# A change to a kernel

A Trainium2 kernel in Tile for eight cores. Each change is traced through the code before it is run; then its result is given, and at the end why.

## The inputs

From the reference program:

~~~python
kernel_name = 'mk_flamingo_gated_d1_seqx_r8_33a254'
~~~

The reference program's inputs, by name, type and shape, before any split over the cores:

~~~text
x: bfloat16 [16, 128, 256]
ctx_2048: bfloat16 [16, 128, 256]
g_xattn: bfloat16 [1]
g_ffn: bfloat16 [1]
L0_xattn_ssm_kernel: bfloat16 [16, 256]
L0_xattn_D: bfloat16 [16]
L0_ffn_Wg: bfloat16 [256, 8]
L0_ffn_W1: bfloat16 [8, 256, 352]
L0_ffn_W3: bfloat16 [8, 256, 352]
L0_ffn_W2: bfloat16 [8, 352, 256]
L0_ffn_sw1: bfloat16 [256, 352]
L0_ffn_sw3: bfloat16 [256, 352]
L0_ffn_sw2: bfloat16 [352, 256]
~~~

## The kernel

This version passes the check below.

~~~python
import numpy as np
import ml_dtypes
from concourse import mybir, bass
G = [list(range(8))]
BF = mybir.dt.bfloat16
HF = mybir.dt.float16
F32 = mybir.dt.float32
F32R = mybir.dt.float32r
U16 = mybir.dt.uint16
U32 = mybir.dt.uint32
ALU = mybir.AluOpType
ACT = mybir.ActivationFunctionType
AX = mybir.AxisListType
ET = mybir.EngineType
EPS = 1e-5
EIGHT = ("core_a", "core_b", "hbm")
def input_shard_spec():
    return {
        "x": (None, EIGHT, None),
        "ctx_2048": (None, EIGHT, None),
        "L0_xattn_ssm_kernel": (EIGHT, None),
        "L0_xattn_D": (EIGHT,),
        "L0_ffn_W1": (EIGHT, None, None),
        "L0_ffn_W3": (EIGHT, None, None),
        "L0_ffn_W2": (EIGHT, None, None),
    }
def kernel(tc, ins, outs):
    nc = tc.nc
    out = outs[0]
    X, C = ins["x"], ins["ctx_2048"]
    V, A, P, T, S = nc.vector, nc.scalar, nc.gpsimd, nc.tensor, nc.sync
    p = np.arange(128)
    b_, j_ = p // 8, p % 8
    before = (b_[:, None] < b_[None, :]).astype(np.float32)
    same = (b_[:, None] == b_[None, :]).astype(np.float32)
    within = same * (j_[:, None] < j_[None, :])
    bfc = np.concatenate([before, same, within - same], 1)
    iok = np.broadcast_to(np.repeat(np.arange(1, 257), 16)[None, :], (128, 4096))
    slot_base = np.broadcast_to((256.0 * np.arange(8) + 1)[None, :, None], (128, 8, 2)).reshape(128, 16)
    reset = np.ones((128, 8, 16), np.float32)
    reset[:, :, 0] = 0
    iotap = 128.0 * np.arange(16)[None, :] + p[:, None] + 1.0
    f32c = np.concatenate([iotap, slot_base, reset.reshape(128, 128)], 1).astype(np.float32)
    c_bf = nc.inline_tensor(bfc.astype(ml_dtypes.bfloat16), name="c_bf")
    c_iok = nc.inline_tensor(iok[0:1].astype(np.float16), name="c_iok")
    c_f = nc.inline_tensor(f32c, name="c_f")
    with (
        tc.sbuf_pool(name="sb", bufs=1) as sb,
        tc.sbuf_pool(name="zp", bufs=4) as zp,
        tc.sbuf_pool(name="slp", bufs=8) as slp,
        tc.psum_pool(name="pst", bufs=2) as pst,
        tc.manual_schedule(engines={ET.PE, ET.DVE, ET.Activation, ET.Pool, ET.SP}),
    ):
        psy_cm = tc.psum_pool(name="psy", bufs=3)
        psy = psy_cm.__enter__()
        def tile(shape, dt, name):
            return sb.tile(shape, dt, name=name)
        kpad = tile([1, 384], BF, "kpad")
        cc_t = tile([128, 2, 256], BF, "cc_t")
        xx_t = tile([128, 2, 256], BF, "xx_t")
        D_bf = tile([128, 2], BF, "D_bf")
        g_bf = tile([128, 2], BF, "g_bf")
        toep = tile([128, 2, 256], BF, "toep")
        K = ins["L0_xattn_ssm_kernel"]
        onesf = tile([128, 128], F32, "onesf")
        warm = tile([128, 512], BF, "warm")
        V.memset(warm[:], 1.0)
        V.memset(kpad[:, 0:128], 0.0)
        k1 = K[1:2, :]
        S.dma_start(out=toep[:, 1, :], in_=bass.AP(k1.tensor, k1.offset - 127, [[1, 128], [1, 256]]))
        S.dma_start(out=xx_t[:, 1, :], in_=X[:, 8:16, :])
        S.dma_start(out=cc_t[:, 1, :], in_=C[:, 8:16, :])
        S.dma_start(out=kpad[:, 128:384], in_=K[0:1, :])
        S.dma_start(out=D_bf[:], in_=ins["L0_xattn_D"][:].unsqueeze(0).broadcast_to([128, 2]))
        S.dma_start(out=g_bf[:, 0:1], in_=ins["g_xattn"][:].unsqueeze(0).broadcast_to([128, 1]))
        S.dma_start(out=cc_t[:, 0, :], in_=C[:, 0:8, :])
        S.dma_start(out=xx_t[:, 0, :], in_=X[:, 0:8, :])
        pre = tile([1, 8], F32, "pre")
        V.memset(onesf[:], 1.0)
        A.activation(pre[:], onesf[0:1, 0:8], ACT.Exp)
        kb = kpad[:, 128:384]
        S.dma_start(out=toep[:, 0, :], in_=bass.AP(kb.tensor, kb.offset - 127, [list(kb.ap[0]), [1, 128], [1, 256]]))
        S.dma_start(out=g_bf[:, 1:2], in_=ins["g_ffn"][:].unsqueeze(0).broadcast_to([128, 1]))
        wg = tile([128, 2, 8], BF, "wg")
        S.dma_start(out=wg[:], in_=ins["L0_ffn_Wg"].rearrange("(c p) e -> p c e", p=128))
        cbf = tile([128, 384], BF, "cbf")
        S.dma_start(out=cbf[:], in_=c_bf[:, :])
        bef, sam, wms = cbf[:, 0:128], cbf[:, 128:256], cbf[:, 256:384]
        cf = tile([128, 160], F32, "cf")
        S.dma_start(out=cf[:], in_=c_f[:, :])
        iotap_t, slotb, rst = cf[:, 0:16], cf[:, 16:32].rearrange("p (e h) -> p e h", e=8), cf[:, 32:160]
        def wload(w1, w3, w2, nm):
            a = tile([128, 2, 352], BF, nm + "1")
            b = tile([128, 2, 352], BF, nm + "3")
            c = tile([128, 3, 256], BF, nm + "2")
            S.dma_start(out=a[:], in_=w1.rearrange("(c p) f -> p c f", p=128))
            S.dma_start(out=b[:], in_=w3.rearrange("(c p) f -> p c f", p=128))
            S.dma_start(out=c[:, 0:2, :], in_=w2[0:256, :].rearrange("(c p) f -> p c f", p=128))
            S.dma_start(out=c[0:96, 2, :], in_=w2[256:352, :])
            return a, b, c
        sw = wload(ins["L0_ffn_sw1"][:, :], ins["L0_ffn_sw3"][:, :], ins["L0_ffn_sw2"][:, :], "s")
        iok_t = tile([128, 256, 16], HF, "iok_t")
        S.dma_start(out=iok_t[:].rearrange("p s k -> p (s k)"), in_=c_iok[0:1, :].broadcast_to([128, 4096]))
        ew = wload(ins["L0_ffn_W1"][0], ins["L0_ffn_W3"][0], ins["L0_ffn_W2"][0], "e")
        xn = tile([128, 2, 256], BF, "xn")
        xn_all = tile([128, 8, 2, 256], BF, "xn_all")
        msk = tile([128, 2, 8], BF, "msk")
        msk_all = tile([128, 8, 2, 8], BF, "msk_all")
        oe = tile([128, 2, 256], BF, "oe")
        oe_all = [tile([128, 8, 128], BF, f"oe_all{i}") for i in range(4)]
        fin = [tile([128, n], BF, f"fin{i}") for i, n in enumerate((128, 128, 128, 128))]
        fin_all = [tile([128, 8, 256], BF, f"fin_all{h}") for h in range(2)]
        I_bf = tile([128, 128], BF, "I_bf")
        I_f = tile([128, 128], F32, "I_f")
        J_bf = tile([128, 128], BF, "J_bf")
        up = tile([128, 128], BF, "up")
        mhalf = tile([128, 2], F32, "mhalf")
        i8 = tile([128, 8], U32, "i8")
        ctr = tile([128, 2, 128], BF, "ctr")
        ones_h = tile([128, 128], HF, "ones_h")
        def select(t, pattern, base, mult, op, init, fill):
            V.memset(t[:], init)
            P.affine_select(out=t[:], in_=t[:], pattern=pattern, base=base, channel_multiplier=mult, compare_op=op, fill=fill)
        select(I_bf, [[-1, 128]], 0, 1, ALU.not_equal, 0.0, 1.0)
        select(up, [[1, 128]], -127, 1, ALU.is_ge, 1.0, 0.0)
        select(J_bf, [[1, 128]], -127, 1, ALU.not_equal, 0.0, 1.0)
        select(I_f, [[-1, 128]], 0, 1, ALU.not_equal, 0.0, 1.0)
        P.memset(mhalf[:], -0.5)
        P.iota(i8[:], pattern=[[1, 8]], base=0, channel_multiplier=0)
        P.memset(ctr[:], -1.0 / 256)
        P.affine_select(out=ctr[:, 0, :], in_=ctr[:, 0, :], pattern=[[-1, 128]], base=0, channel_multiplier=1,
                        compare_op=ALU.not_equal, fill=255.0 / 256)
        P.memset(ones_h[:], 1.0)
        pid = V.partition_id()
        dump = [None]
        def heat(n, cols=256):
            for _ in range(n):
                T.matmul(dump[0][:, 0:cols], warm[:, 0:128], warm[:, 0:cols], start=True, stop=True)
        def new_dump(pool, tag):
            dump[0] = pool.tile([128, 512], F32, name="dump", tag=tag)
        new_dump(psy, "y")
        H = (1, 0)
        cx = [tile([128, 2, 16, 12], BF, f"cx{h}") for h in range(2)]
        ch = [tile([128, 2, 16, 8], BF, f"ch{h}") for h in range(2)]
        cl = [tile([128, 2, 16, 8], BF, f"cl{h}") for h in range(2)]
        qx = [tile([128, 2, 16, 16], F32, f"qx{h}") for h in range(2)]
        def c_transposes(h):
            pt = pst.tile([128, 2, 128], BF, name="pt", tag="pt")
            for lc in range(2):
                T.transpose(pt[:, lc, :], cc_t[:, h, lc * 128:lc * 128 + 128], I_bf[:])
            s = pt[:].rearrange("p c (b j) -> p (c b) j", j=8)
            d = cx[h][:].rearrange("p c b k -> p (c b) k")
            A.copy(d[:, :, 4:12], s)
            A.copy(d[:, :, 0:4], s[:, :, 4:8])
        def c_split(h):
            c = cx[h][:].rearrange("p c b k -> p (c b) k")[:, :, 4:12]
            f = lambda t: t[:].rearrange("p c b j -> p (c b) j")
            V.tensor_scalar(out=f(ch[h]).bitcast(U16), in0=c.bitcast(U16), scalar1=0xFFF0, scalar2=None, op0=ALU.bitwise_and)
            V.tensor_tensor(out=f(cl[h]), in0=c, in1=f(ch[h]), op=ALU.subtract)
        kvt = [[[tile([128, 784], F32R, f"kv{h}{lc}{u}") for u in range(2)] for lc in range(2)] for h in range(2)]
        def kv(engs, h, lc, u):
            c = cx[h][:, lc]
            o = kvt[h][lc][u]
            c4 = c[:, :, 4:12]
            s = (ch if u == 0 else cl)[h][:, lc]
            def win(off, step, n):
                return bass.AP(c4.tensor, c4.offset + off, [list(c4.ap[0]), [step, n], [12, 16], [1, 8]])
            if engs[0]:
                engs[0].tensor_tensor(out=o[:, 0:256].rearrange("p (s b i) -> p s b i", s=2, b=16), in0=win(0, -4, 2),
                                      in1=s.unsqueeze(1).broadcast_to([128, 2, 16, 8]), op=ALU.mult)
            if engs[1]:
                engs[1].tensor_tensor(out=o[:, 256:784].rearrange("p (d b i) -> p d b i", d=3, b=16)[:, :, :, 0:8], in0=win(-1, -1, 3),
                                      in1=s.unsqueeze(1).broadcast_to([128, 3, 16, 8]), op=ALU.mult)
        def dup(h, lc, u):
            o = kvt[h][lc][u][:, 256:784].rearrange("p (g i) -> p g i", i=11)
            A.copy(o[:, :, 8:11], o[:, :, 0:3])
        tt = tile([128, 2, 256], F32R, "tt")
        tl = tile([128, 2, 128], F32R, "tl")
        tm = tile([128, 2, 128], BF, "tm")
        DI = tile([128, 2, 128], BF, "DI")
        tg = tile([128, 2], F32, "tg")
        qs = tile([128, 2, 6], F32, "qs")
        qmv = tile([128, 2, 2], F32, "qmv")
        qve = tile([128, 2], F32, "qve")
        qrs = tile([128, 2], F32, "qrs")
        qn = tile([128, 2, 256], F32, "qn")
        def toep_mask(h):
            V.tensor_tensor(out=tm[:, h, :], in0=toep[:, h, 0:128], in1=up[:], op=ALU.mult)
        def toep_mm(h, tp, part):
            if part == 0:
                T.matmul(tp[:, 128:256], J_bf[:], toep[:, h, 128:256], start=True, stop=True)
                T.matmul(tp[:, 0:128], J_bf[:], tm[:, h, :], start=True, stop=False)
            else:
                T.matmul(tp[:, 0:128], I_bf[:], DI[:, h, :], start=False, stop=True)
                A.copy(tt[:, h, :], tp[:])
        def toep_lo(h, tp):
            V.tensor_tensor(out=tl[:, h, :], in0=tp[:, 0:128], in1=tt[:, h, 0:128].bitcast(F32), op=ALU.subtract)
        def qstats(h):
            V.bn_aggr(qmv[:, h, :], qs[:, h, :])
            V.tensor_scalar(out=qve[:, h:h + 1], in0=qmv[:, h, 1:2], scalar1=EPS, scalar2=None, op0=ALU.add)
            P.tensor_tensor(out=qrs[:, h:h + 1], in0=qve[:, h:h + 1], in1=mhalf[:, 0:1], op=ALU.pow)
        def qnorm(h):
            V.tensor_scalar(out=qrs[:, h:h + 1], in0=qrs[:, h:h + 1], scalar1=tg[:, 0:1], scalar2=None, op0=ALU.mult)
            V.tensor_scalar(out=qn[:, h, :], in0=xx_t[:, h, :], scalar1=qmv[:, h, 0:1], scalar2=qrs[:, h:h + 1], op0=ALU.subtract, op1=ALU.mult)
        def q_transposes(h):
            pt = pst.tile([128, 2, 128], F32, name="ptq", tag="pt")
            for lc in range(2):
                T.transpose(pt[:, lc, :], qn[:, h, lc * 128:lc * 128 + 128], I_f[:])
            d = qx[h][:].rearrange("p c b k -> p (c b) k")
            s = pt[:].rearrange("p c (b j) -> p (c b) j", j=8)
            A.copy(d[:, :, 4:12], s)
            d0, s4 = d[:, :, 0:4], s[:, :, 4:8]
            A.copy(bass.AP(d0.tensor, d0.offset, [list(d0.ap[0]), [16, 32], [12, 2], [1, 4]]),
                   bass.AP(s4.tensor, s4.offset, [list(s4.ap[0]), [8, 32], [-4, 2], [1, 4]]))
        def conv_passes(h, lc):
            m, s, l = tt[:, h, 0:128], tt[:, h, 128:256], tl[:, h, :]
            if lc == 0:
                return [(m, kvt[h][0][0]), (l, kvt[h][0][0]), (m, kvt[h][0][1])]
            return [(s, kvt[h][0][0]), (s, kvt[h][0][1]), (m, kvt[h][1][0]), (l, kvt[h][1][0]), (m, kvt[h][1][1])]
        def conv_tile():
            return psy.tile([128, 4, 256], F32, name="y", tag="y")
        def conv_pass(y, w, k, first, last):
            T.matmul(y[:].rearrange("p s k -> p (s k)")[:, 0:432], w, k[:, 0:432], start=first, stop=last)
            T.matmul(y[:, 2:4, 0:176], w, k[:, 432:784].rearrange("p (d i) -> p d i", d=2), start=first, stop=last)
        def conv(h, lc):
            y = conv_tile()
            ps = conv_passes(h, lc)
            for n, (w, k) in enumerate(ps):
                conv_pass(y, w, k, n == 0, n == len(ps) - 1)
            return y
        def z_tile():
            return zp.tile([128, 9, 128], F32, name="z", tag="z")
        def z_mults(h, lc, z, y, *between):
            q = qx[h][:, lc]
            q0 = q[:, :, 4:12]
            def qv(off, step, n):
                return bass.AP(q0.tensor, q0.offset + off, [list(q0.ap[0]), [step, n], [16, 16], [1, 8]])
            zz = lambda a, b: z[:, a:b].rearrange("p s (b j) -> p s b j", j=8)
            V.tensor_tensor(out=zz(0, 2), in0=y[:, 0, :].rearrange("p (s b j) -> p s b j", s=2, b=16), in1=qv(0, -4, 2), op=ALU.mult)
            if between:
                between[0]()
            y1 = y[:, 1, 0:176]
            def yv(off, step):
                return bass.AP(y1.tensor, y1.offset + off, [list(y1.ap[0]), [step, 3], [11, 16], [1, 8]])
            V.tensor_tensor(out=zz(2, 5), in0=yv(0, 256), in1=qv(-1, -1, 3), op=ALU.mult)
            for f in between[1:]:
                f()
            V.tensor_tensor(out=zz(5, 8), in0=yv(1, 257), in1=qv(1, 1, 3), op=ALU.mult)
        def conv_part(y, w, k, part, first, last):
            if part == 0:
                T.matmul(y[:, 0:432], w, k[:, 0:432], start=first, stop=last)
            else:
                T.matmul(y[:], w, k[:, 432:784].rearrange("p (d i) -> p d i", d=2), start=first, stop=last)
        def z_mults_parts(h, lc, z, ya, yb, *between):
            q0 = qx[h][:, lc][:, :, 4:12]
            def qv(off, step):
                return bass.AP(q0.tensor, q0.offset + off, [list(q0.ap[0]), [step, 2], [16, 16], [1, 8]])
            def zz(a, step):
                t = z[:, a, :]
                return bass.AP(t.tensor, t.offset, [list(t.ap[0]), [step * 128, 2], [8, 16], [1, 8]])
            def yv(t, off, step):
                return bass.AP(t.tensor, t.offset + off, [list(t.ap[0]), [step, 2], [11, 16], [1, 8]])
            a1, b2 = ya[:, 256:432], yb[:, 0, :]
            V.tensor_tensor(out=zz(0, 1), in0=ya[:, 0:256].rearrange("p (s b j) -> p s b j", s=2, b=16), in1=qv(0, -4), op=ALU.mult)
            V.tensor_tensor(out=zz(2, 3), in0=yv(a1, 0, 1), in1=qv(-1, 2), op=ALU.mult)
            for f in between:
                f()
            V.tensor_tensor(out=zz(3, 1), in0=yv(b2, 0, 176), in1=qv(-2, -1), op=ALU.mult)
            V.tensor_tensor(out=zz(6, 1), in0=yv(b2, 2, 177), in1=qv(2, 1), op=ALU.mult)
        def z_fold(z):
            P.tensor_tensor(out=z[:, 2:5], in0=z[:, 2:5], in1=z[:, 5:8], op=ALU.add)
            P.tensor_tensor(out=z[:, 0:2], in0=z[:, 0:2], in1=z[:, 2:4], op=ALU.add)
        def z_sum(h, lc, z, o, slots=range(8)):
            T.matmul(o, I_bf[:], xx_t[:, h, lc * 128:lc * 128 + 128], start=True, stop=False)
            for i in slots:
                T.matmul(o, z[:, i, :], I_f[:], is_transpose=True, start=False, stop=(i == slots[-1]))
        x1 = tile([128, 2, 256], F32, "x1")
        x1T = tile([128, 2, 128], F32, "x1T")
        xs = tile([128, 2, 2, 6], F32, "xs")
        mv = tile([128, 2, 2], F32, "mv")
        rs = tile([128, 2], F32, "rs")
        lg = tile([128, 2, 8], F32, "lg")
        lmax = tile([128, 2, 8], F32, "lmax")
        idx = tile([128, 2, 8], U32, "idx")
        nm = tile([128, 2], F32, "nm")
        ex = tile([128, 2, 8], F32, "ex")
        se = tile([128, 2], F32, "se")
        gate = tile([128, 2], F32, "gate")
        wgc = tile([128, 2, 8], F32, "wgc")
        def x_transposes(h, dst):
            pt = pst.tile([128, 2, 128], BF, name="ptx", tag="pt")
            for lc in range(2):
                T.transpose(pt[:, lc, :], xx_t[:, h, lc * 128:lc * 128 + 128], I_bf[:])
            for lc in range(2):
                A.copy(dst[lc], pt[:, lc, :])
        def centred_router(pw):
            for o in range(2):
                for i in range(2):
                    T.matmul(pw[:, o, :], ctr[:, 0 if i == o else 1, :], wg[:, i, :], start=(i == 0), stop=(i == 1))
        def logit_mm(h, lc, pl):
            T.matmul(pl[:], x1T[:, lc, :], wgc[:, lc, :], start=(lc == 0), stop=(lc == 1))
        def x1_transpose(h, lc):
            pt = pst.tile([128, 128], F32, name="ptx1", tag="pt")
            T.transpose(pt[:], x1[:, h, lc * 128:lc * 128 + 128], I_f[:])
            A.copy(x1T[:, lc, :], pt[:])
        def row_rs(h):
            P.tensor_tensor(out=rs[:, h:h + 1], in0=mv[:, h, 1:2], in1=mhalf[:, 0:1], op=ALU.pow)
        def add_eps(h):
            V.tensor_scalar(out=mv[:, h, 1:2], in0=mv[:, h, 1:2], scalar1=EPS, scalar2=None, op0=ALU.add)
        def gate_exp(h):
            A.activation(ex[:, h, :], lg[:, h, :], ACT.Exp, bias=nm[:, h:h + 1], scale=rs[:, h:h + 1], accum_out=se[:, h:h + 1])
        fin_outs = [fin_all[0][:], fin_all[1][:]]
        with tc.collective(replica_groups=G, shared_outs=[xn_all[:], msk_all[:], *[t[:] for t in oe_all]] + fin_outs, sems=9) as cc:
            def gather(dst, src, sem):
                cc.remote_dma_broadcast_einops(dst, src, remote_sem=cc.sems[sem], repeat="R p f -> S p R f")
            tp1 = pst.tile([128, 256], F32, name="tp", tag="pt")
            heat(9)
            toep_mask(1)
            V.bn_stats(qs[:, 1, :], xx_t[:, 1, :])
            qstats(1)
            toep_mm(1, tp1, 0)
            heat(2)
            c_transposes(1)
            c_split(1)
            P.tensor_tensor(out=DI[:], in0=I_bf[:].unsqueeze(1).broadcast_to([128, 2, 128]), in1=D_bf[:].unsqueeze(2).broadcast_to([128, 2, 128]), op=ALU.mult)
            A.activation(tg[:, 0:1], g_bf[:, 0:1], ACT.Tanh)
            kv((P, P), 1, 0, 1)
            heat(7)
            toep_mm(1, tp1, 1)
            kv((V, V), 1, 0, 0)
            qnorm(1)
            dup(1, 0, 0)
            heat(3)
            y10 = conv_tile()
            (p0, p1, p2) = conv_passes(1, 0)
            c_transposes(0)
            conv_pass(y10, *p0, True, False)
            dup(1, 0, 1)
            q_transposes(1)
            toep_lo(1, tp1)
            kv((V, V), 1, 1, 0)
            kv((P, P), 1, 1, 1)
            conv_pass(y10, *p1, False, False)
            conv_pass(y10, *p2, False, True)
            dup(1, 1, 0)
            c_split(0)
            toep_mask(0)
            tp0 = pst.tile([128, 256], F32, name="tp", tag="pt")
            y11 = conv_tile()
            ps11 = conv_passes(1, 1)
            conv_pass(y11, *ps11[0], True, False)
            conv_pass(y11, *ps11[1], False, False)
            toep_mm(0, tp0, 0)
            dup(1, 1, 1)
            toep_mm(0, tp0, 1)
            conv_pass(y11, *ps11[2], False, False)
            conv_pass(y11, *ps11[3], False, False)
            conv_pass(y11, *ps11[4], False, True)
            kv((P, P), 0, 0, 1)
            z10, z11, z00, z01 = (z_tile() for _ in range(4))
            def q0_stats():
                V.bn_stats(qs[:, 0, :], xx_t[:, 0, :])
            z_mults(1, 0, z10, y10, q0_stats, lambda: V.bn_aggr(qmv[:, 0, :], qs[:, 0, :]))
            V.tensor_scalar(out=qve[:, 0:1], in0=qmv[:, 0, 1:2], scalar1=EPS, scalar2=None, op0=ALU.add)
            kv((V, V), 0, 0, 0)
            P.tensor_tensor(out=qrs[:, 0:1], in0=qve[:, 0:1], in1=mhalf[:, 0:1], op=ALU.pow)
            dup(0, 0, 1)
            px10 = pst.tile([128, 144], F32, name="px10", tag="pt")
            z_sum(1, 0, z10, px10[:, 0:128])
            pw = px10[:, 128:144].rearrange("p (o e) -> p o e", o=2)
            centred_router(pw)
            dup(0, 0, 0)
            A.copy(x1[:, 1, 0:128], px10[:, 0:128])
            A.copy(wgc[:], pw)
            kv((P, P), 0, 1, 0)
            kv((None, P), 0, 1, 1)
            V.tensor_scalar(out=qrs[:, 0:1], in0=qrs[:, 0:1], scalar1=tg[:, 0:1], scalar2=None, op0=ALU.mult)
            V.tensor_scalar(out=qn[:, 0, :], in0=xx_t[:, 0, :], scalar1=qmv[:, 0, 0:1], scalar2=qrs[:, 0:1], op0=ALU.subtract, op1=ALU.mult)
            toep_lo(0, tp0)
            y00 = conv_tile()
            ps00 = conv_passes(0, 0)
            conv_pass(y00, *ps00[0], True, False)
            q_transposes(0)
            conv_pass(y00, *ps00[2], False, False)
            dup(0, 1, 0)
            conv_pass(y00, *ps00[1], False, True)
            z_mults(1, 1, z11, y11)
            kv((V, None), 0, 1, 1)
            y01 = [psy.tile(sh, F32, name=f"y01{i}", tag="y") for i, sh in enumerate(([128, 432], [128, 2, 176]))]
            ps01 = conv_passes(0, 1)
            dup(0, 1, 1)
            x_transposes(0, [z00[:, 8, :], z01[:, 8, :]])
            for i in range(4):
                conv_part(y01[0], *ps01[i], 0, i == 0, False)
            A.activation(tg[:, 1:2], g_bf[:, 1:2], ACT.Tanh)
            conv_part(y01[0], *ps01[4], 0, False, True)
            for i in range(5):
                conv_part(y01[1], *ps01[i], 1, i == 0, i == 4)
            z_fold(z11)
            z_mults(0, 0, z00, y00)
            P.tensor_tensor(out=z00[:, 0:4], in0=z00[:, 0:4], in1=z00[:, 4:8], op=ALU.add)
            P.tensor_tensor(out=z00[:, 0:2], in0=z00[:, 0:2], in1=z00[:, 2:4], op=ALU.add)
            P.tensor_tensor(out=z00[:, 0], in0=z00[:, 0], in1=z00[:, 1], op=ALU.add)
            z_mults_parts(0, 1, z01, *y01, lambda: V.bn_stats(xs[:, 1, 0, :], x1[:, 1, 0:128]))
            x1_transpose(1, 0)
            px11 = pst.tile([128, 128], F32, name="px11", tag="pt")
            z_sum(1, 1, z11, px11[:], (0, 1, 4))
            A.copy(x1[:, 1, 128:256], px11[:])
            zr = tile([128, 128], F32, "zr")
            V.tensor_reduce(out=zr[:], in_=z01[:, 2:9].rearrange("p s k -> p k s"), axis=AX.X, op=ALU.add)
            pl0 = psy.tile([128, 8], F32, name="pl0", tag="y")
            parts = [(z00[:, 8], 0), (z01[:, 0], 1), (z01[:, 1], 1), (z00[:, 0], 0), (zr[:], 1)]
            def logit_part(i):
                u, lc = parts[i]
                T.matmul(pl0[:], u, wgc[:, lc, :], start=(i == 0), stop=(i == 4))
            logit_part(0)
            logit_part(1)
            x1_transpose(1, 1)
            pl1 = pst.tile([128, 8], F32, name="pl", tag="pt")
            logit_part(2)
            logit_mm(1, 0, pl1)
            logit_mm(1, 1, pl1)
            logit_part(3)
            logit_part(4)
            pxy = [psy.tile([128, 128], F32, name=f"pxy{i}", tag="y") for i in range(2)]
            z_sum(0, 0, z00, pxy[0][:], (0,))
            for i, u in enumerate((z01[:, 0], z01[:, 1], zr[:])):
                T.matmul(pxy[1][:], u, I_f[:], is_transpose=True, start=(i == 0), stop=(i == 2))
            for lc in range(2):
                A.copy(x1[:, 0, lc * 128:lc * 128 + 128], pxy[lc][:])
            V.bn_stats(xs[:, 1, 1, :], x1[:, 1, 128:256])
            V.bn_aggr(mv[:, 1, :], xs[:, 1])
            V.max(lmax[:, 1, :], pl1[:])
            add_eps(1)
            V.max_index(idx[:, 1, :], lmax[:, 1, :], pl1[:])
            V.tensor_tensor(out=msk[:, 1, :], in0=i8[:], in1=idx[:, 1, 0:1].broadcast_to([128, 8]), op=ALU.is_equal)
            V.max(lmax[:, 0, :], pl0[:])
            V.max_index(idx[:, 0, :], lmax[:, 0, :], pl0[:])
            V.tensor_tensor(out=msk[:, 0, :], in0=i8[:], in1=idx[:, 0, 0:1].broadcast_to([128, 8]), op=ALU.is_equal)
            A.copy(lg[:, 1, :], pl1[:])
            row_rs(1)
            gather(msk_all[:].rearrange("p c h e -> p c (h e)"), msk[:].rearrange("p h e -> p (h e)"), 0)
            def x_norm(h):
                V.tensor_scalar(out=xn[:, h, :], in0=x1[:, h, :], scalar1=mv[:, h, 0:1], scalar2=rs[:, h:h + 1], op0=ALU.subtract, op1=ALU.mult)
            x_norm(1)
            for lc in range(2):
                V.bn_stats(xs[:, 0, lc, :], pxy[lc][:])
            V.bn_aggr(mv[:, 0, :], xs[:, 0])
            gather(xn_all[:, :, 1, :], xn[:, 1, :], 1)
            cc.wait_inc(cc.sems[0], 16, acquire=[msk_all[:]])
            mo = tile([128, 16], BF, "mo")
            sc16 = tile([128, 16], BF, "sc16")
            posm = tile([128, 16], HF, "posm")
            Pk = tile([128, 256, 16], BF, "Pk")
            mt = tile([128, 8, 16], BF, "mt")
            scan = tile([128, 8, 16], BF, "scan")
            V.tensor_copy(mo[:], msk_all[:].rearrange("p c h e -> p (c h) e")[:, :, bass.ds(pid, 1)].rearrange("p k o -> p (k o)"))
            add_eps(0)
            row_rs(0)
            nmr = tile([128, 1], F32, "nmr")
            P.tensor_scalar(out=nmr[:], in0=mv[:, 0, 0:1], scalar1=rs[:, 0:1], scalar2=-1.0, op0=ALU.mult, op1=ALU.mult)
            for h in H:
                P.tensor_scalar(out=nm[:, h:h + 1], in0=lmax[:, h, 0:1], scalar1=rs[:, h:h + 1], scalar2=-1.0, op0=ALU.mult, op1=ALU.mult)
            V.tensor_tensor_scan(out=sc16[:], data0=onesf[:, 0:16], data1=mo[:], initial=0.0, op0=ALU.mult, op1=ALU.add)
            xnT = tile([128, 2, 256], BF, "xnT")
            def own_transposes(h):
                pt = pst.tile([128, 2, 128], BF, name="ptn", tag="pt")
                for dc in range(2):
                    T.transpose(pt[:, dc, :], xn[:, h, dc * 128:dc * 128 + 128], I_bf[:])
                A.copy(xnT[:, :, h * 128:h * 128 + 128], pt[:])
            new_dump(pst, "pt")
            heat(4, 128)
            own_transposes(1)
            A.copy(lg[:, 0, :], pl0[:])
            A.activation(xn[:, 0, :], x1[:, 0, :], ACT.Identity, bias=nmr[:], scale=rs[:, 0:1])
            gather(xn_all[:, :, 0, :], xn[:, 0, :], 2)
            cc.wait_inc(cc.sems[1], 16, acquire=[xn_all[:, :, 1, :]])
            cc.wait_inc(cc.sems[2], 16, acquire=[xn_all[:, :, 0, :]])
            heat(6, 128)
            def hidden_mm(w, rhs, f, n0, n, ph):
                m = 128 if f < 2 else 96
                for u in range(2):
                    for dc in range(2):
                        T.matmul(ph[0:m, u, :], w[u][:, dc, f * 128:f * 128 + m], rhs[:, dc, n0:n0 + n], start=(dc == 0), stop=(dc == 1))
            def hidden_act(f, n, ph):
                m = 128 if f < 2 else 96
                sl = slp.tile([128, 256], F32, name="sl", tag="sl")
                A.activation(sl[0:m, 0:n], ph[0:m, 0, :], ACT.Silu)
                return sl
            def hidden_mul(hT, f, n0, n, ph, sl):
                m = 128 if f < 2 else 96
                V.tensor_tensor(out=hT[0:m, f, n0:n0 + n], in0=ph[0:m, 1, :], in1=sl[0:m, 0:n], op=ALU.mult)
            def ffn_out(w, hT, po, t, a=0, b=256):
                for f in range(3):
                    m = 128 if f < 2 else 96
                    T.matmul(po[:], hT[0:m, f, t * 128:t * 128 + 128], w[2][0:m, f, a:b], start=(f == 0), stop=(f == 2))
            psy_cm.__exit__(None, None, None)
            psf_cm = tc.psum_pool(name="psf", bufs=6)
            psf = psf_cm.__enter__()
            shT = tile([128, 3, 256], BF, "shT")
            def shared_hidden(h, f0, nf):
                ph = psf.tile([128, nf, 2, 128], F32, name=f"ph{h}{f0}", tag="y")
                for f in range(nf):
                    hidden_mm(sw, xnT, f0 + f, h * 128, 128, ph[:, f])
                return ph
            def shared_act(h, f0, nf, ph):
                m = 128 if f0 < 2 else 96
                sl = slp.tile([128, 2, 128], F32, name="sl", tag="sl")
                A.activation(sl[0:m, 0:nf, :], ph[0:m, :, 0, :], ACT.Silu)
                return sl
            def shared_mul(h, f0, nf, ph, sl):
                m = 128 if f0 < 2 else 96
                V.tensor_tensor(out=shT[0:m, f0:f0 + nf, h * 128:h * 128 + 128], in0=ph[0:m, :, 1, :], in1=sl[0:m, 0:nf, :], op=ALU.mult)
            pm16 = dump[0][:, 256:272]
            T.matmul(pm16, wms, mo[:], start=True, stop=False)
            T.matmul(pm16, bef, sc16[:, 15:16].broadcast_to([128, 16]), start=False, stop=False)
            T.matmul(pm16, sam, sc16[:], start=False, stop=True)
            sh1 = [(1, f0, nf, shared_hidden(1, f0, nf)) for f0, nf in ((0, 2), (2, 1))]
            V.scalar_tensor_tensor(out=posm[:].rearrange("p (h c) -> p c h", h=2), in0=pm16.rearrange("p (c h) -> p c h", h=2), scalar=1.0,
                                   in1=mo[:].rearrange("p (c h) -> p c h", h=2), op0=ALU.add, op1=ALU.mult)
            def onehots(s, h):
                V.tensor_tensor(out=Pk[:, s * 128:s * 128 + 128, h * 8:h * 8 + 8], in0=posm[:, h * 8:h * 8 + 8].unsqueeze(1).broadcast_to([128, 128, 8]),
                                in1=iok_t[:, s * 128:s * 128 + 128, h * 8:h * 8 + 8], op=ALU.is_equal)
            onehots(0, 1)
            onehots(1, 1)
            V.tensor_copy(mt[:], msk_all[:].rearrange("p c h e -> p e (c h)"))
            onehots(0, 0)
            gate_exp(1)
            gate_exp(0)
            A.activation(pre[:], onesf[0:1, 0:8], ACT.Silu)
            V.tensor_tensor_scan(out=scan[:].rearrange("p e k -> p (e k)"), data0=rst, data1=mt[:].rearrange("p e k -> p (e k)"),
                                 initial=0.0, op0=ALU.mult, op1=ALU.add)
            onehots(1, 0)
            sl1 = [shared_act(*u) for u in sh1]
            shared_mul(*sh1[0], sl1[0])
            xdT = tile([128, 2, 256], BF, "xdT")
            ehT = tile([128, 3, 256], BF, "ehT")
            order = [(c, h) for h in H for c in range(8)]
            def dispatch(s, pd, ks):
                for n in ks:
                    c, h = order[n]
                    for dc in range(2):
                        T.matmul(pd[dc], xn_all[:, c, h, dc * 128:dc * 128 + 128], Pk[:, s * 128:s * 128 + 128, h * 8 + c], start=(n == 0), stop=(n == 15))
            def evac(s, pd):
                for dc in range(2):
                    A.copy(xdT[:, dc, s * 128:s * 128 + 128], pd[dc])
            pd = [[psf.tile([128, 128], F32, name=f"pd{s}{dc}", tag="y") for dc in range(2)] for s in range(2)]
            pd = [[t[:] for t in u] for u in pd]
            dispatch(0, pd[0], range(8))
            dispatch(1, pd[1], range(8))
            own_transposes(0)
            pp = pst.tile([128, 8, 16], F32, name="pp", tag="pt")
            T.matmul(pp[:], wms, mt[:], start=True, stop=False)
            T.matmul(pp[:], bef, scan[:, :, 15:16].broadcast_to([128, 8, 16]), start=False, stop=False)
            T.matmul(pp[:], sam, scan[:], start=False, stop=True)
            own_m = mt[:].rearrange("p e (c h) -> p e c h", h=2)[:, :, bass.ds(pid, 1), :]
            own_p = pp[:].rearrange("p e (c h) -> p e c h", h=2)[:, :, bass.ds(pid, 1), :]
            own = tile([128, 8, 2], F32, "own")
            keep = tile([128, 8, 2], F32, "keep")
            V.tensor_tensor(out=own[:], in0=own_p, in1=slotb, op=ALU.add)
            V.scalar_tensor_tensor(out=keep[:], in0=own_p, scalar=256.0, in1=own_m, op0=ALU.is_lt, op1=ALU.mult)
            V.reciprocal(gate[:], se[:])
            V.tensor_tensor(out=own[:], in0=own[:], in1=keep[:], op=ALU.mult)
            shared_mul(*sh1[1], sl1[1])
            sid = tile([128, 2], F32, "sid")
            V.tensor_reduce(out=sid[:], in_=own[:].rearrange("p e h -> p h e"), axis=AX.X, op=ALU.add)
            V.tensor_scalar(out=gate[:], in0=gate[:], scalar1=tg[:, 1:2], scalar2=None, op0=ALU.mult)
            dg = tile([128, 2, 128], HF, "dg")
            for h in range(2):
                V.tensor_scalar(out=dg[:, h, :], in0=I_bf[:], scalar1=sid[:, h:h + 1], scalar2=None, op0=ALU.mult)
            dispatch(0, pd[0], range(8, 16))
            evac(0, pd[0])
            dispatch(1, pd[1], range(8, 13))
            ps_ = pst.tile([128, 256], F32, name="ps_", tag="pt")
            sl_bc = tile([128, 256], HF, "sl_bc")
            Q = tile([128, 16, 256], BF, "Q")
            half = [[2 * e + s for e in range(8)] for s in range(2)]
            def make_q(ks, eng=V):
                for k in ks:
                    eng.tensor_scalar(out=Q[:, k, :], in0=sl_bc[:], scalar1=iotap_t[:, k:k + 1], scalar2=None, op0=ALU.is_equal)
            def expert_hidden(s):
                phs = [psf.tile([128, 2, 128], F32, name=f"pe{f}", tag="y") for f in range(3)]
                sl = []
                for f in range(3):
                    hidden_mm(ew, xdT, f, s * 128, 128, phs[f])
                    sl.append(hidden_act(f, 128, phs[f]))
                return phs, sl
            def expert_mul(s, phs, sl):
                for f in range(3):
                    hidden_mul(ehT, f, s * 128, 128, phs[f], sl[f])
            oe_sems = (3, 4, 7, 8)
            def expert_out(s, i):
                pe = pst.tile([128, 128], F32, name=f"pe{s}{i}", tag="pt")
                ffn_out(ew, ehT, pe, s, i * 128, i * 128 + 128)
                A.copy(oe[:, s, i * 128:i * 128 + 128], pe[:])
                gather(oe_all[2 * s + i][:], oe[:, s, i * 128:i * 128 + 128], oe_sems[2 * s + i])
            T.matmul(ps_[:], ones_h[:], dg[:].rearrange("p h t -> p (h t)"), start=True, stop=True)
            A.copy(sl_bc[:], ps_[:])
            e0 = expert_hidden(0)
            dispatch(1, pd[1], range(13, 16))
            evac(1, pd[1])
            make_q(half[0][0:1])
            make_q(half[0][6:8], P)
            expert_mul(0, *e0)
            sh0 = [(0, 0, 2, shared_hidden(0, 0, 2))]
            sl0 = shared_act(*sh0[0])
            expert_out(0, 0)
            make_q(half[1][7:8], P)
            make_q(half[0][1:5])
            shared_mul(*sh0[0], sl0)
            e1 = expert_hidden(1)
            expert_out(0, 1)
            expert_mul(1, *e1)
            sh0.append((0, 2, 1, shared_hidden(0, 2, 1)))
            make_q(half[0][5:6])
            base = tile([128, 2, 256], F32, "base")
            def shared_out(h):
                po = psf.tile([128, 256], F32, name=f"po{h}", tag="y")
                ffn_out(sw, shT, po, h)
                return po
            pieces = [(0, 0, 128), (0, 128, 256), (1, 0, 128), (1, 128, 256)]
            pm = [psf.tile([128, 128], F32, name=f"pm{i}", tag="y") for i in range(4)]
            def combine(i, s, ns=range(8)):
                h, a, b = pieces[i]
                src = oe_all[2 * s + i % 2]
                for n in ns:
                    T.matmul(pm[i][:], Q[:, half[s][n], h * 128:h * 128 + 128], src[:, n, :], start=(s == 0 and n == 0), stop=(s == 1 and n == 7))
            sl0 = shared_act(*sh0[1])
            po1 = shared_out(1)
            expert_out(1, 0)
            expert_out(1, 1)
            shared_mul(*sh0[1], sl0)
            make_q(half[1][0:6])
            for i, sem in enumerate(oe_sems):
                cc.wait_inc(cc.sems[sem], 16, acquire=[oe_all[i][:]])
            combine(0, 0)
            po0 = shared_out(0)
            A.activation(base[:, 1, :], po1[:], ACT.Identity, scale=tg[:, 1:2])
            P.tensor_tensor(out=base[:, 1, :], in0=base[:, 1, :], in1=x1[:, 1, :], op=ALU.add)
            V.scalar_tensor_tensor(out=base[:, 0, :], in0=po0[:], scalar=tg[:, 1:2], in1=x1[:, 0, :], op0=ALU.mult, op1=ALU.add)
            make_q(half[1][6:7])
            def finish(i):
                h, a, b = pieces[i]
                combine(i, 1)
                V.scalar_tensor_tensor(out=fin[i][:], in0=pm[i][:], scalar=gate[:, h:h + 1], in1=base[:, h, a:b], op0=ALU.mult, op1=ALU.add)
                cc.remote_dma_broadcast_einops(
                    fin_all[h][:, :, a:b], fin[i][:].rearrange_multi_partition("(b j) l -> b j l", j=8),
                    remote_sem=cc.sems[5 + h], repeat="R b j l -> S (b R) j l")
            combine(2, 0)
            combine(1, 0, range(0, 4))
            finish(0)
            combine(1, 0, range(4, 8))
            finish(1)
            finish(2)
            combine(3, 0)
            finish(3)
            for h in range(2):
                cc.wait_inc(cc.sems[5 + h], 32, acquire=[fin_all[h][:]])
            psf_cm.__exit__(None, None, None)
        for h in range(2):
            (S if h == 0 else A).dma_start(out=out.rearrange("b (c h j) l -> h (b c) (j l)", h=2, j=8)[h], in_=fin_all[h][:].rearrange("p j l -> p (j l)"))
~~~

## The check

Each version is built for the chip and then run in the instruction-level simulator with its race detector on. The run must end, and the outputs must be finite and agree with the reference within bounds. A version can fail by a data race, a semaphore race, a deadlock, NaN or inf, wrong values, a read of memory that it has not written, or a refusal by the build. The simulator fills memory that was never written with NaN and refuses most reads of bytes that still belong to an earlier tile. Tile gives a tile its slot at its first write; tiles of one tag take their slots in the order in which the code first writes them, while other ready work may be reordered; a deadlock over slots is found when the kernel is built.

## Change 1, to the kernel above

~~~diff
--- before.py
+++ after.py
@@ -1,6 +1,7 @@
 import numpy as np
 import ml_dtypes
 from concourse import mybir, bass
+from concourse.libnrt import ArmIdentity, PhysicalAddress, get_dma_mask_from_physical
 G = [list(range(8))]
 BF = mybir.dt.bfloat16
 HF = mybir.dt.float16
@@ -109,7 +110,7 @@
         oe = tile([128, 2, 256], BF, "oe")
         oe_all = [tile([128, 8, 128], BF, f"oe_all{i}") for i in range(4)]
         fin = [tile([128, n], BF, f"fin{i}") for i, n in enumerate((128, 128, 128, 128))]
-        fin_all = [tile([128, 8, 256], BF, f"fin_all{h}") for h in range(2)]
+        fin_d = nc.dram_tensor("fin_d", [16, 8, 2, 8, 256], BF)
         I_bf = tile([128, 128], BF, "I_bf")
         I_f = tile([128, 128], F32, "I_f")
         J_bf = tile([128, 128], BF, "J_bf")
@@ -309,7 +310,7 @@
             V.tensor_scalar(out=mv[:, h, 1:2], in0=mv[:, h, 1:2], scalar1=EPS, scalar2=None, op0=ALU.add)
         def gate_exp(h):
             A.activation(ex[:, h, :], lg[:, h, :], ACT.Exp, bias=nm[:, h:h + 1], scale=rs[:, h:h + 1], accum_out=se[:, h:h + 1])
-        fin_outs = [fin_all[0][:], fin_all[1][:]]
+        fin_outs = [fin_d[:]]
         with tc.collective(replica_groups=G, shared_outs=[xn_all[:], msk_all[:], *[t[:] for t in oe_all]] + fin_outs, sems=9) as cc:
             def gather(dst, src, sem):
                 cc.remote_dma_broadcast_einops(dst, src, remote_sem=cc.sems[sem], repeat="R p f -> S p R f")
@@ -643,9 +644,6 @@
                 h, a, b = pieces[i]
                 combine(i, 1)
                 V.scalar_tensor_tensor(out=fin[i][:], in0=pm[i][:], scalar=gate[:, h:h + 1], in1=base[:, h, a:b], op0=ALU.mult, op1=ALU.add)
-                cc.remote_dma_broadcast_einops(
-                    fin_all[h][:, :, a:b], fin[i][:].rearrange_multi_partition("(b j) l -> b j l", j=8),
-                    remote_sem=cc.sems[5 + h], repeat="R b j l -> S (b R) j l")
             combine(2, 0)
             combine(1, 0, range(0, 4))
             finish(0)
@@ -654,8 +652,19 @@
             finish(2)
             combine(3, 0)
             finish(3)
-            for h in range(2):
-                cc.wait_inc(cc.sems[5 + h], 32, acquire=[fin_all[h][:]])
+            for arm in tc.SwitchCoreId([ET.Pool], n=128):
+                rank, chip = arm.logical % 8, arm.pa.phys // 8 * 8
+                root = next(chip + k for k in range(8) if ArmIdentity(chip + k, n=128).logical % 8 == 0)
+                to = PhysicalAddress.from_phys(root, node_id=arm.node_id_4)
+                mask = get_dma_mask_from_physical(arm.pa.phys, root)
+                for i, (h, a, b) in enumerate(pieces):
+                    cc.remote_dma(fin_d[:, rank, h, :, a:b], fin[i][:], remote_sem=cc.sems[5 + h],
+                                  pid=to.pnc, routing_id=to.rid, dma_engine_mask=mask)
+                if rank == 0:
+                    n_eng = bin(mask).count("1")
+                    print("mask", hex(mask))
+                    for h in range(2):
+                        cc.wait_inc(cc.sems[5 + h], 2 * 8 * n_eng, acquire=[fin_d[:, :, h]])
             psf_cm.__exit__(None, None, None)
         for h in range(2):
-            (S if h == 0 else A).dma_start(out=out.rearrange("b (c h j) l -> h (b c) (j l)", h=2, j=8)[h], in_=fin_all[h][:].rearrange("p j l -> p (j l)"))
+            (S if h == 0 else A).dma_start(out=out.rearrange("b (c h j) l -> h b c (j l)", h=2, j=8)[h], in_=fin_d[:, :, h].rearrange("b c j l -> b c (j l)"))
~~~

### Trace

1. The diff, hunk by hunk.
   - Import: `ArmIdentity`, `PhysicalAddress` and `get_dma_mask_from_physical` are added.
   - The two SBUF tiles `fin_all{h}` ([128, 8, 256] BF) go. `fin_d`, a DRAM tensor [16, 8, 2, 8, 256] BF, arrives.
   - `fin_outs` becomes `[fin_d[:]]`, so `shared_outs` holds one DRAM view in place of two SBUF views.
   - `finish(i)` loses its broadcast on `cc.sems[5 + h]`.
   - The waits for 32 on sems 5 and 6, run by every core, go. A `SwitchCoreId` on Pool with n=128 arrives. Each arm sends four pieces to a root, and only the arm with `rank == 0` waits.
   - The output DMAs on S and A read `fin_d` instead of `fin_all`.

2. Names and space. Is any reader of `fin_all` left? `fin_outs`, `finish`, the wait and the final DMA were its uses in the printed kernel, and all four are rewritten. SBUF shrinks by 2 × 8 × 256 × 2 = 8192 bytes per partition. `fin_d` holds 16·8·2·8·256 = 524288 elements, 1 MiB, in HBM. No space fault follows.

3. Shapes of the send. `fin_d[:, rank, h, :, a:b]` is [16, 8, 128], that is (b, j, l). `fin[i][:]` is [128, 128], with partition p = 8b + j. Could the rank difference be refused? The passing code has `S.dma_start(out=xx_t[:, 1, :], in_=X[:, 8:16, :])`, a [128, 256] destination against a [16, 8, 256] source, so ordinary DMAs take the pair. Whether `remote_dma` is equally lenient is not visible. The flat order agrees: element (b, j, l) comes from row 8b + j, the order in which x was loaded.

4. Addresses in `fin_d`. For rank 0, piece 0 writes [:, 0, 0, :, 0:128] and piece 1 writes [:, 0, 0, :, 128:256]. Pieces 2 and 3 write h = 1. Rank 3 writes [:, 3, ...] and rank 7 writes [:, 7, ...]. The regions are disjoint: 8 ranks × 4 pieces × 16384 elements = 524288, exactly the tensor. On the root no element is missed or written twice.

5. The output view. `out.rearrange("b (c h j) l -> h b c (j l)", h=2, j=8)[h]` is [16, 8, 2048], and `fin_d[:, :, h].rearrange("b c j l -> b c (j l)")` is [16, 8, 2048]. For c = 0, h = 1, j = 0 the output row is 8, which matches the load `X[:, 8:16, :]` into slot h = 1. The last, c = 7, h = 1, j = 7, is row 127. Indexing is right where `fin_d` holds data.

6. Source of the sends. Does each send see its `fin[i]`? `V.scalar_tensor_tensor(out=fin[i][:], ...)` writes all 128 × 128 elements for i = 0..3 before the switch in program order. Tile places the semaphores between VectorE and the later reader. Pool is issuing a DMA out of SBUF, and the PSUM ban on Pool and DMA does not enter, since `fin` is SBUF.

7. Semaphore count on the root. Sems 5 and 6 each receive two pieces from eight ranks, 16 sends. The wait is `2 * 8 * n_eng`, where n_eng is the bit count of rank 0's own mask, root to root. With masks of 16 bits that is 256; with 2 bits it is 32. Each send uses its sender's mask, `get_dma_mask_from_physical(arm.pa.phys, root)`. Do all eight masks have the same bit count, and does each send post one increment per engine? The Trainium skill's DMA page says a DMA's completion counts the engines taking part, and that on the software and hardware paths the total is made up to 16 in either case; for a masked remote DMA the Trainium skill does not say. If the counts agree, the threshold is the full sum and no subset of sends can satisfy it. If they disagree, the wait could hang or pass early. The helper's body is left out, so this stays possible only. The `print("mask", ...)` acts at build time and changes no instruction.

8. Order from the wait to the output on the root. `cc.wait_inc(..., acquire=[fin_d[:, :, h]])` stands on Pool inside the arm, and the output DMAs stand on S and A outside it. The acquire names the same view that the DMA reads, and Tile orders such accesses across engines. On the root this closes as far as the printed lines show.

9. The other seven cores. Who writes their `fin_d` before the output DMA reads it?
   - `fin_d` is declared once per core, as one instance in each core's memory.
   - The destination of every send is `to = PhysicalAddress.from_phys(root, ...)`, with root chosen by `logical % 8 == 0`. For rank 1, rank 4 and rank 7 alike the address is rank 0's core.
   - No local DMA, memset or other send writes `fin_d` elsewhere.
   - The output DMAs are outside `if rank == 0` and outside the switch, so all eight cores execute `in_=fin_d[:, :, h]`.
   - On ranks 1 to 7 that is a read of 2 × 16 × 8 × 2048 elements of DRAM that nothing has filled.
   
   Before the change, the broadcast with repeat "S (b R) j l" filled `fin_all` on every core, and every core waited for 32. The removed waits went with that fill, and neither is replaced on the seven cores.

10. Could that read be harmless? It would be if only rank 0's `out` were compared and unwritten DRAM were not tracked. The check states that a read of memory never written fails and that such memory is NaN. `input_shard_spec` covers inputs only, and no printed line restricts the output to rank 0. Were the read itself tolerated, the DMA would copy NaN into seven outputs.

11. PSUM and tags. `finish` keeps its matmuls and its one VectorE instruction. `pm[0..3]` keep their slots in `psf`, and no tag order changes. `psf_cm.__exit__` still follows all readers of `pm`. Nothing here breaks.

12. Weighing. The root's layout and coverage are right. A build refusal over a DRAM `shared_outs` or the 128-arm switch, and a hang from unequal engine counts, are both possible but rest on unprinted code. The one fault the printed lines establish on every schedule is that ranks 1 to 7 read a `fin_d` that no one wrote. The forecast is a read of unwritten memory at the final output DMAs, with NaN in those outputs as its close alternative.

Verdict before the run: it reads memory that it has not written, or goes out of bounds (chance of passing: 32 in 100).

### Result

The version produced NaN or inf.

~~~text
concourse.bass_interp.WorkerFailure: Worker process crashed during simulation: 2 (exit code 1), 3 (exit code 1), 4 (exit code 1), 5 (exit code 1), 6 (exit code 1), 8 (exit code 1)
Worker 2 raised bass_rust.NonfiniteError: fin_d has 262144 nan elements, 100%
(The other workers' errors are in this exception's `raised`, and on stderr.)
~~~

## Trying a fix

Step 9 found this. Worker 2's 262144 elements are 16 × 8 × 8 × 256, one `h` half of `fin_d`, wholly NaN. A repair must fill and await every reader's `fin_d`; writing `out` only on rank 0 would leave seven outputs unwritten.

~~~diff
--- before.py
+++ after.py
@@ -655,15 +655,13 @@
             for arm in tc.SwitchCoreId([ET.Pool], n=128):
                 rank, chip = arm.logical % 8, arm.pa.phys // 8 * 8
-                root = next(chip + k for k in range(8) if ArmIdentity(chip + k, n=128).logical % 8 == 0)
-                to = PhysicalAddress.from_phys(root, node_id=arm.node_id_4)
-                mask = get_dma_mask_from_physical(arm.pa.phys, root)
-                for i, (h, a, b) in enumerate(pieces):
-                    cc.remote_dma(fin_d[:, rank, h, :, a:b], fin[i][:], remote_sem=cc.sems[5 + h],
-                                  pid=to.pnc, routing_id=to.rid, dma_engine_mask=mask)
-                if rank == 0:
-                    n_eng = bin(mask).count("1")
-                    print("mask", hex(mask))
-                    for h in range(2):
-                        cc.wait_inc(cc.sems[5 + h], 2 * 8 * n_eng, acquire=[fin_d[:, :, h]])
+                for peer in range(chip, chip + 8):
+                    to = PhysicalAddress.from_phys(peer, node_id=arm.node_id_4)
+                    mask = get_dma_mask_from_physical(arm.pa.phys, peer)
+                    for i, (h, a, b) in enumerate(pieces):
+                        cc.remote_dma(fin_d[:, rank, h, :, a:b], fin[i][:], remote_sem=cc.sems[5 + h],
+                                      pid=to.pnc, routing_id=to.rid, dma_engine_mask=mask)
+                n_eng = sum(bin(get_dma_mask_from_physical(peer, arm.pa.phys)).count("1") for peer in range(chip, chip + 8))
+                for h in range(2):
+                    cc.wait_inc(cc.sems[5 + h], 2 * n_eng, acquire=[fin_d[:, :, h]])
             psf_cm.__exit__(None, None, None)
         for h in range(2):
~~~

Each core now receives four disjoint pieces from all eight ranks, exactly filling its `fin_d`, and both output DMAs follow the announced counts. Each wait sums the incoming masks' bits and doubles them for two pieces. The main risk is that a masked send does not add one per mask bit, or that the 32 sends per arm meet a build limit. Direct sends into DRAM remain; the single destination goes. Chance of passing: 62 in 100.

The patched version passed the check.

The pass bears out that filling each core's `fin_d` removes the NaN read; the patched version was not run on a chip. It cures the fault, but gives up the single root: each core issues 32 sends. "must fill and await" is too strong: reading only on rank 0 removes the read too, if the other `out` copies are not needed. One count per mask bit was a guess at left-out helper code.

## Why change 1 failed

The deciding rule, that never-written memory is NaN, comes from the check. A second settled rule removes the question of waiting: the join pads the arms that announce nothing up to the largest total, so the final reads on the seven cores were ordered after that count, and yet had no data. Before the change, the broadcast with `repeat="R b j l -> S (b R) j l"` pushed each piece to all eight cores, which protected the output DMAs everywhere.

On a chip the seven extra reads would copy stale HBM into those outputs and leave the root's result untouched.

The trace in hindsight. Step 9 decided it: the root is the sole destination, while all cores read. The trace put a never-written read first and NaN as its close alternative; the message shows the NaN form, raised on `fin_d`. The message lists six workers; that the seventh core besides the root reads an unfilled `fin_d` too follows from the code, not from the message.

Step 8 is false in "`cc.wait_inc(...)` stands on Pool inside the arm": by default it executes nothing and only declares a count. Step 1 errs likewise in "run by every core" and "only the arm with `rank == 0` waits": that arm only declares the count, and the output DMAs after the join wait for it on every core. Step 9 is false in "neither is replaced on the seven cores" as to the waits: the join pads the count for reads after it; the fill alone is missing.

The sums 524288, 8192, 256, 32 and row 127 recount correctly. Step 7 rested on the left-out mask helper. The patched version sums the masks of all senders instead of multiplying one by 8; whether the old product differed is not shown, so the doubt stays open for the failing version. Step 3's doubt is settled: the patched version keeps the send's shapes and passes. So is step 12's doubt over a DRAM `shared_outs` and the 128-arm switch, since both remain in it.

To carry over. When a broadcast to all cores becomes a send to one root, check every reader of the destination, the output DMA included: either it moves under the root's condition, or its own core's copy is still filled.
